# A change to a kernel

A Trainium2 kernel in Tile for eight cores. Each change is traced through the code before it is run; then its result is given, and at the end why.

## The inputs

From the reference program:

~~~python
kernel_name = 'mk_conv_attn_hybrid_d2_conv_nchw768_r2_1fb899'
~~~

The reference program's inputs, by name, type and shape, before any split over the cores:

~~~text
x: bfloat16 [8, 384, 32, 32]
L0_conv_conv_w: bfloat16 [384, 412]
L0_conv_conv_b: bfloat16 [384]
L1_attn_Wq: bfloat16 [384, 384]
L1_attn_Wk: bfloat16 [384, 384]
L1_attn_Wv: bfloat16 [384, 384]
L1_attn_Wo: bfloat16 [384, 384]
L1_attn_bo: bfloat16 [384]
L1_ffn_in_weight: bfloat16 [1536, 384]
L1_ffn_in_bias: bfloat16 [1536]
L1_ffn_out_weight: bfloat16 [1536, 384]
~~~

## The kernel

This version passes the check below.

~~~python
from contextlib import ExitStack
from concourse import mybir
import concourse.bass as bass
from concourse.libnrt import (
    PhysicalAddress,
    get_dma_mask_from_physical,
    logical_to_physical_core_id,
)
BF = mybir.dt.bfloat16
F32 = mybir.dt.float32
ALU = mybir.AluOpType
AF = mybir.ActivationFunctionType
AX = mybir.AxisListType
ET = mybir.EngineType
N = 1024
C = 384
NH = 12
HID = 1536
SCALE = 32 ** (-0.5)
QW = 256
LIMIT = 60.0
SENDS = [(0, 512), (512, 256), (768, 256)]
PIECES = [(ci, j) for ci in range(3) for j in range(3)]
def input_shard_spec():
    return {"x": (("core_a", "core_b", "hbm"), None, None, None)}
def _ap(view, offset, dims):
    return bass.AP(view.tensor, view.offset + offset, [list(view.ap[0])] + dims)
def kernel(tc, ins, outs):
    nc = tc.nc
    out = outs[0]
    pid = nc.sync.partition_id()
    x = ins["x"].rearrange("o (j p) h w -> (o p) j (h w)", p=128)
    V, S, G, PE, SP = nc.vector, nc.scalar, nc.gpsimd, nc.tensor, nc.sync
    with (
        tc.sbuf_pool(name="const", bufs=1) as cp,
        tc.sbuf_pool(name="acts", bufs=1) as ap_,
        tc.sbuf_pool(name="work", bufs=2) as wp,
        tc.sbuf_pool(name="pT", bufs=8) as pp,
        tc.psum_pool(name="ring", bufs=3) as rp,
        tc.psum_pool(name="acc", bufs=1) as accp,
        ExitStack() as es,
    ):
        def ring(dt=F32, name="ring"):
            return rp.tile([128, 2, 512 if dt == F32 else 1024], dt, name=name, tag="ring")
        tail = [False]
        strips = [False]
        def mm(o, lhsT, rhs, start, stop):
            if not strips[0]:
                PE.matmul(o, lhsT=lhsT, rhs=rhs, start=start, stop=stop)
                return
            for h in range(4):
                PE.matmul(o[32 * h:32 * h + 32], lhsT=lhsT[:, 32 * h:32 * h + 32], rhs=rhs, start=start, stop=stop,
                          tile_position=(0, 32 * h))
        def bank(tag, dt=F32):
            if tail[0] and tag == "fb":
                return ring(dt, "tb")[:, 0, :]
            return accp.tile([128, 512 if dt == F32 else 1024], dt, name=tag, tag=tag)
        pro = ExitStack()
        scr = pro.enter_context(tc.sbuf_pool(name="scr", bufs=1))
        S.preload_act_table_set("natural_log_exp_and_others")
        xs = scr.tile([128, 3, N], BF, name="xs")
        SP.dma_start(out=xs[:, 0], in_=x[:, 0])
        S.dma_start(out=xs[:, 1], in_=x[:, 1])
        SP.dma_start(out=xs[:, 2], in_=x[:, 2])
        wc_nat = scr.tile([128, 3, C + 28], BF, name="wc_nat")
        SP.dma_start(out=wc_nat[:], in_=ins["L0_conv_conv_w"].rearrange("(m p) c -> p m c", p=128))
        w_nat = {}
        for nm in ("Wq", "Wk", "Wv"):
            w_nat[nm] = scr.tile([128, 3, C], BF, name=f"{nm}_nat")
            SP.dma_start(out=w_nat[nm][:], in_=ins[f"L1_attn_{nm}"].rearrange("(m p) c -> p m c", p=128))
        bias_nat = cp.tile([18, 128], BF, name="bias_nat")
        SP.dma_start(out=bias_nat[0:3], in_=ins["L0_conv_conv_b"].rearrange("(m p) -> m p", p=128))
        SP.dma_start(out=bias_nat[3:6], in_=ins["L1_attn_bo"].rearrange("(m p) -> m p", p=128))
        SP.dma_start(out=bias_nat[6:18], in_=ins["L1_ffn_in_bias"].rearrange("(m p) -> m p", p=128))
        idf = cp.tile([128, 128], F32, name="idf")
        G.memset(idf[:], 0.0)
        G.affine_select(out=idf[:], in_=idf[:], pattern=[[-1, 128]], compare_op=ALU.not_equal,
                        fill=1.0, base=0, channel_multiplier=1)
        ident = cp.tile([128, 128], BF, name="ident")
        G.tensor_copy(out=ident[:], in_=idf[:])
        gind = scr.tile([128, 3, 32], F32, name="gind")
        G.memset(gind[:], 1.0 / 12)
        for j in range(3):
            G.affine_select(out=gind[:, j], in_=gind[:, j], pattern=[[-12, 32]], compare_op=ALU.is_ge,
                            fill=0.0, base=128 * j, channel_multiplier=1)
            G.affine_select(out=gind[:, j], in_=gind[:, j], pattern=[[12, 32]], compare_op=ALU.is_ge,
                            fill=0.0, base=11 - 128 * j, channel_multiplier=-1)
        gindT = scr.tile([32, C], F32, name="gindT")
        G.memset(gindT[:], 1.0)
        G.affine_select(out=gindT[:], in_=gindT[:], pattern=[[1, C]], compare_op=ALU.is_ge,
                        fill=0.0, base=0, channel_multiplier=-12)
        G.affine_select(out=gindT[:], in_=gindT[:], pattern=[[-1, C]], compare_op=ALU.is_ge,
                        fill=0.0, base=11, channel_multiplier=12)
        onef = cp.tile([128, 128], F32, name="onef")
        G.memset(onef[:], 1.0)
        regs = {}
        mean_w = cp.tile([128, 128], BF, name="mean_w")
        G.memset(mean_w[:], 1.0 / C)
        ones_w = cp.tile([128, 128], BF, name="ones_w")
        G.memset(ones_w[:], 1.0)
        mask = cp.tile([128, 32], BF, name="mask")
        maskf = cp.tile([128, 32], F32, name="maskf")
        G.memset(maskf[:], 0.0)
        for q in range(4):
            G.affine_select(out=maskf[:], in_=maskf[:], pattern=[[-1, 32]], compare_op=ALU.not_equal,
                            fill=1.0, base=-32 * q, channel_multiplier=1)
        G.tensor_copy(out=mask[:], in_=maskf[:])
        hself = cp.tile([128, 4], F32, name="hself")
        G.memset(hself[:], 1.0)
        G.affine_select(out=hself[:], in_=hself[:], pattern=[[-32, 4]], compare_op=ALU.is_ge, fill=0.0, base=0, channel_multiplier=1)
        G.affine_select(out=hself[:], in_=hself[:], pattern=[[32, 4]], compare_op=ALU.is_ge, fill=0.0, base=31, channel_multiplier=-1)
        hsel = cp.tile([128, 4], BF, name="hsel")
        G.tensor_copy(out=hsel[:], in_=hself[:])
        fpad = scr.tile([128, 3, 38, 38], BF, name="fpad")
        G.memset(fpad[:, :, 0:3, :], 0.0)
        G.memset(fpad[:, :, 35:38, :], 0.0)
        G.memset(fpad[:, :, 3:35, 0:3], 0.0)
        G.memset(fpad[:, :, 3:35, 35:38], 0.0)
        invf = scr.tile([13, 104 + N + 104], BF, name="invf")
        G.memset(invf[:, 104 + N:], 0.0)
        corrP = scr.tile([13, 104 + N], BF, name="corrP")
        G.memset(corrP[:, 0:104], 0.0)
        def transpose_w_pe(src):
            pt = ring(BF, "ptw")
            for m in range(3):
                for j in range(3):
                    col = (j % 2) * C + m * 128
                    PE.transpose(pt[:, j // 2, col:col + 128], src[:, m, j * 128:(j + 1) * 128], ident[:])
            return pt
        def ptw_a(dst, pt, cpy):
            cpy(out=dst[:, 0:2, :], in_=pt[:, 0, 0:2 * C].rearrange("p (j c) -> p j c", j=2))
        def ptw_b(dst, pt, cpy):
            cpy(out=dst[:, 2, :], in_=pt[:, 1, 0:C])
        def row_sums(w, m, rs):
            junk = wp.tile([128, C], BF, name="junk", tag="junk")
            S.activation(out=junk[:], in_=w[:, m, :], func=AF.Copy, scale=-1.0 / C, accum_out=rs[:, m:m + 1])
        ms = es.enter_context(tc.manual_schedule(engines={ET.PE, ET.Activation, ET.DVE}))
        st = wp.tile([128, 3, 2, 6], F32, name="st")
        mv = wp.tile([128, 3, 2], F32, name="mv")
        for j in (0, 2):
            for hh in range(2):
                V.bn_stats(out=st[:, j, hh, :], in_=xs[:, j, hh * 512:(hh + 1) * 512])
            V.bn_aggr(out=mv[:, j, :], in_=st[:, j].rearrange("p a b -> p (a b)"))
        f2 = scr.tile([128, 3, N], BF, name="f2")
        S.activation(out=f2[:, 0], in_=xs[:, 1], func=AF.Square, scale=1.0 / 32, accum_out=mv[:, 1, 1:2])
        S.activation(out=f2[:, 1], in_=xs[:, 1], func=AF.Copy, scale=1.0 / 1024, accum_out=mv[:, 1, 0:1])
        sq = wp.tile([128, 2], F32, name="sq")
        m02 = mv[:, 0:3:2, :]
        V.tensor_mul(out=sq[:], in0=m02[:, :, 0], in1=m02[:, :, 0])
        V.tensor_add(out=m02[:, :, 1], in0=m02[:, :, 1], in1=sq[:])
        wcT = scr.tile([128, 3, C], BF, name="wcT")
        ptw = transpose_w_pe(wc_nat)
        pg = bank("fb")
        for j in (1, 0, 2):
            PE.matmul(pg[0:32, 0:2], lhsT=gind[:, j, :], rhs=mv[:, j, :], start=(j == 1), stop=(j == 2))
        rsum = {}
        for nm in ("Wq", "Wk", "Wv"):
            rsum[nm] = cp.tile([128, 3], F32, name=f"rs{nm}")
        def center_w(nm):
            for m in range(3):
                G.tensor_scalar(out=w_nat[nm][:, m, :], in0=w_nat[nm][:, m, :], scalar1=rsum[nm][:, m:m + 1], scalar2=1.0,
                                op0=ALU.add, op1=ALU.mult)
        gs = wp.tile([32, 4], F32, name="gs")
        V.tensor_copy(out=gs[:, 0:2], in_=pg[0:32, 0:2])
        V.tensor_mul(out=gs[:, 2:3], in0=gs[:, 0:1], in1=gs[:, 0:1])
        V.scalar_tensor_tensor(out=gs[:, 2:3], in0=gs[:, 1:2], scalar=1e-5, in1=gs[:, 2:3], op0=ALU.add, op1=ALU.subtract)
        ptw_b(wcT, ptw, V.tensor_copy)
        for m in range(2):
            row_sums(w_nat["Wq"], m, rsum["Wq"])
        S.activation(out=gs[:, 3:4], in_=gs[:, 2:3], func=AF.Ln)
        ab = wp.tile([32, 2], F32, name="ab")
        S.activation(out=ab[:, 0:1], in_=gs[:, 3:4], func=AF.Exp, scale=-0.5)
        V.scalar_tensor_tensor(out=ab[:, 1:2], in0=gs[:, 0:1], scalar=-1.0, in1=ab[:, 0:1], op0=ALU.mult, op1=ALU.mult)
        row_sums(w_nat["Wq"], 2, rsum["Wq"])
        for m in range(3):
            row_sums(w_nat["Wk"], m, rsum["Wk"])
        ptw_a(wcT, ptw, V.tensor_copy)
        center_w("Wq")
        wT = {nm: cp.tile([128, 3, C], BF, name=f"{nm}T") for nm in ("Wq", "Wk", "Wv")}
        center_w("Wk")
        pg2 = bank("pvden")
        for j in range(3):
            PE.matmul(pg2[:, 2 * j:2 * j + 2], lhsT=gindT[:, j * 128:(j + 1) * 128], rhs=ab[:], start=True, stop=True)
        abc = wp.tile([128, 3, 2], F32, name="abc")
        V.tensor_copy(out=abc[:], in_=pg2[:, 0:6].rearrange("p (j t) -> p j t", t=2))
        biasT = cp.tile([128, 18], F32, name="biasT")
        pb = bank("fb", BF)
        PE.transpose(pb[:, 0:18], bias_nat[:], ident[0:18, 0:18])
        S.copy(out=biasT[:], in_=pb[:, 0:18])
        fin = fpad[:, :, 3:35, 3:35]
        for j in range(3):
            V.tensor_scalar(out=fin[:, j], in0=xs[:, j].rearrange("p (r c) -> p r c", c=32), scalar1=abc[:, j, 0:1],
                            scalar2=abc[:, j, 1:2], op0=ALU.mult, op1=ALU.add)
        wcP = scr.tile([128, 3, 128], BF, name="wcP")
        G.memset(wcP[:], 0.0)
        wpv, wnv = wcP[:], wc_nat[:]
        for jj, kk in enumerate((2, 1, 0, 4, 5, 6, 3)):
            G.tensor_copy(out=_ap(wpv, jj, [[128, 3], [32, 4]]), in_=_ap(wnv, C + kk, [[C + 28, 3], [7, 4]]))
        sh = scr.tile([13, 4, 4, 32], BF, name="sh")
        G.memset(sh[:], 0.0)
        shv, idv = sh[:], ident[0:13, :]
        G.tensor_copy(out=_ap(shv, 0, [[129, 3], [32, 3]]), in_=_ap(idv, 0, [[1, 3], [3, 3]]))
        G.tensor_copy(out=_ap(shv, 96, [[129, 3]]), in_=_ap(idv, 10, [[1, 3]]))
        G.tensor_copy(out=_ap(shv, 387, [[32, 3], [1, 3]]), in_=_ap(idv, 0, [[3, 3], [1, 3]]))
        G.tensor_copy(out=_ap(shv, 483, [[1, 3]]), in_=_ap(idv, 10, [[1, 3]]))
        G.tensor_copy(out=_ap(shv, 390, [[32, 4]]), in_=_ap(idv, 9, [[0, 4]]))
        S.activation(out=f2[:, 0], in_=xs[:, 0], func=AF.Square, scale=abc[:, 0, 0:1], bias=abc[:, 0, 1:2])
        ptq = transpose_w_pe(w_nat["Wq"])
        ptw_a(wT["Wq"], ptq, S.copy)
        ptw_b(wT["Wq"], ptq, S.copy)
        for j in (1, 2):
            V.tensor_mul(out=f2[:, j].rearrange("p (r c) -> p r c", c=32), in0=fin[:, j], in1=fin[:, j])
        gsb = scr.tile([128, 8, 152], BF, name="gsb")
        dg = scr.tile([128, 8, 13, 32], BF, name="dg")
        t16 = scr.tile([128, 8, 13, 16], BF, name="t16")
        t8 = scr.tile([128, 8, 13, 8], BF, name="t8")
        t4 = scr.tile([128, 8, 13, 4], BF, name="t4")
        tp = scr.tile([128, 8, 13, 2], BF, name="tp")
        mk = mask[:]
        STEPS = (33, 32, 31, 1)
        def gram(bb):
            pgm = ring(F32, "pgm")
            b0 = 2 * bb
            for b2 in range(2):
                for j in range(3):
                    for q in range(4):
                        r = 4 * (b0 + b2) + q
                        PE.matmul(pgm[32 * q:32 * q + 32, b2, 0:152], lhsT=fpad[:, j, 3 + r, 3:35],
                                  rhs=fpad[:, j, r + 3:r + 7, :].rearrange("p a b -> p (a b)"),
                                  start=(j == 0), stop=(j == 2), tile_position=(0, 32 * q))
            S.copy(out=gsb[:, b0:b0 + 2, :], in_=pgm[:, :, 0:152])
        def pick(b0, nb):
            gv = gsb[:, b0:b0 + nb]
            for r0, n, off, step in ((0, 3, 42, 39), (3, 3, 41, 38), (6, 3, 40, 37), (9, 4, 3, 1)):
                V.tensor_mul(out=dg[:, b0:b0 + nb, r0:r0 + n, :], in0=_ap(gv, off, [[152, nb], [step, n], [1, 32]]),
                             in1=_ap(mk, 0, [[0, nb], [0, n], [1, 32]]))
        def tree(b0, nb):
            src = dg
            for w, dst in ((16, t16), (8, t8), (4, t4), (2, tp)):
                V.tensor_add(out=dst[:, b0:b0 + nb], in0=src[:, b0:b0 + nb, :, 0:w], in1=src[:, b0:b0 + nb, :, w:2 * w])
                src = dst
        lnt = scr.tile([13, N], F32, name="lnt")
        invs = scr.tile([13, N], BF, name="invs")
        gram(0)
        pb2 = bank("fb", BF)
        for m in range(3):
            PE.transpose(pb2[:, m * 128:(m + 1) * 128], wcP[:, m, :], ident[:])
        gram(1)
        wccT = scr.tile([128, C], BF, name="wccT")
        S.copy(out=wccT[:], in_=pb2[:, 0:C])
        pick(0, 2)
        pn = ring(F32, "pn")
        for hh in range(2):
            hs = slice(hh * 512, (hh + 1) * 512)
            for j in range(3):
                PE.matmul(pn[0:13, hh, :], lhsT=ones_w[:, 0:13], rhs=f2[:, j, hh * 512:(hh + 1) * 512], start=(j == 0), stop=(j == 2))
            V.tensor_scalar_max(out=lnt[:, hs], in0=pn[0:13, hh, :], scalar1=1e-24)
            if hh == 0:
                for m in range(2):
                    row_sums(w_nat["Wv"], m, rsum["Wv"])
                gram(2)
                pick(2, 2)
            S.activation(out=lnt[:, hs], in_=lnt[:, hs], func=AF.Ln)
            S.activation(out=invf[:, 104 + hh * 512:104 + (hh + 1) * 512], in_=lnt[:, hs], func=AF.Exp, scale=-0.5)
            if hh == 0:
                gram(3)
        tree(0, 4)
        pick(4, 4)
        tree(4, 4)
        iv = invf[0:1, :]
        for fam, (r0, n, k0, E) in enumerate(((0, 3, 1, SP), (3, 3, 1, SP), (6, 3, 1, S), (9, 4, 0, G))):
            step = STEPS[fam]
            E.dma_start(out=invs[r0:r0 + n, :],
                        in_=bass.AP(iv.tensor, iv.offset + 104 + k0 * step, [list(iv.ap[0]), [step, n], [1, N]]))
        row_sums(w_nat["Wv"], 2, rsum["Wv"])
        center_w("Wv")
        ptk = transpose_w_pe(w_nat["Wk"])
        ptw_a(wT["Wk"], ptk, S.copy)
        ptw_b(wT["Wk"], ptk, S.copy)
        wo_nat = cp.tile([128, 3, C], BF, name="Wo_nat")
        SP.dma_start(out=wo_nat[:], in_=ins["L1_attn_Wo"].rearrange("(m p) c -> p m c", p=128))
        win_nat = cp.tile([128, 12, C], BF, name="win_nat")
        SP.dma_start(out=win_nat[:], in_=ins["L1_ffn_in_weight"].rearrange("(m p) c -> p m c", p=128))
        wout = cp.tile([128, 12, C], BF, name="wout")
        SP.dma_start(out=wout[:], in_=ins["L1_ffn_out_weight"].rearrange("(m p) c -> p m c", p=128))
        t = ap_.tile([128, 3, N], BF, name="t")
        pcA, pcB, pcC = ring(F32, "pcA"), ring(F32, "pcB"), ring(F32, "pcC")
        pcv = {(0, 0): pcA[:, 0, :], (1, 0): pcA[:, 1, :], (0, 1): pcB[:, 0, :], (1, 1): pcB[:, 1, :],
               (2, 0): pcC[:, 0, :], (2, 1): pcC[:, 1, :]}
        def conv_f(m, hh):
            for j in range(3):
                PE.matmul(pcv[m, hh], lhsT=wcT[:, j, m * 128:(m + 1) * 128],
                          rhs=fpad[:, j, 3 + 16 * hh:19 + 16 * hh, 3:35], start=(j == 0), stop=False)
            if m == 2:
                PE.matmul(pcv[m, hh], lhsT=ident[:], rhs=xs[:, m, hh * 512:(hh + 1) * 512], start=False, stop=False)
        corrA = scr.tile([128, N], BF, name="corrA")
        tsq = scr.tile([128, 3, N], BF, name="tsq")
        def corr_raw(hh):
            pc = bank(("pvden", "fb")[hh])
            for b in range(4 * hh, 4 * hh + 4):
                for q in range(2):
                    PE.matmul(pc[0:13, (b % 4) * 128:(b % 4 + 1) * 128], lhsT=tp[:, b, :, q], rhs=ident[:],
                              start=(q == 0), stop=(q == 1))
            hs = slice(hh * 512, (hh + 1) * 512)
            V.tensor_mul(out=corrP[:, 104 + hh * 512:104 + (hh + 1) * 512], in0=pc[0:13, :], in1=invs[:, hs])
        def corr_shift(hh):
            pc = bank(("pvden", "fb")[hh])
            for k in range(4):
                for f in range(4):
                    o = 104 + hh * 512 - (STEPS[f] * (k + 1) if k < 3 else 0)
                    PE.matmul(pc[32 * f:32 * f + 32, :], lhsT=sh[:, k, f, :], rhs=corrP[:, o:o + 512],
                              start=(k == 0), stop=(k == 3), tile_position=(0, 32 * f))
            S.copy(out=corrA[:, hh * 512:(hh + 1) * 512], in_=pc[:])
        def conv_mm(hh):
            hs = slice(hh * 512, (hh + 1) * 512)
            for m in (2, 0, 1):
                PE.matmul(pcv[m, hh], lhsT=wccT[:, m * 128:(m + 1) * 128], rhs=corrA[:, hs], start=False, stop=True)
        def conv_t(hh):
            hs = slice(hh * 512, (hh + 1) * 512)
            S.activation(out=t[:, 2, hs], in_=pcv[2, hh], func=AF.Identity, bias=biasT[:, 2:3])
            for m in (0, 1):
                V.scalar_tensor_tensor(out=t[:, m, hs], in0=pcv[m, hh], scalar=biasT[:, m:m + 1],
                                       in1=xs[:, m, hs], op0=ALU.add, op1=ALU.add)
        def conv_sq(hh):
            hs = slice(hh * 512, (hh + 1) * 512)
            S.activation(out=tsq[:, 2, hs], in_=t[:, 2, hs], func=AF.Square)
            S.activation(out=tsq[:, 0, hs], in_=t[:, 0, hs], func=AF.Square)
            V.tensor_mul(out=tsq[:, 1, hs], in0=t[:, 1, hs], in1=t[:, 1, hs])
        for hh in range(2):
            hs = slice(hh * 512, (hh + 1) * 512)
            V.tensor_mul(out=invs[:, hs], in0=invs[:, hs], in1=invf[:, 104 + hh * 512:104 + (hh + 1) * 512])
        rsum["Win"] = cp.tile([128, 12], F32, name="rsWin")
        for m in range(6):
            row_sums(win_nat, m, rsum["Win"])
        conv_f(0, 0)
        conv_f(1, 0)
        corr_raw(0)
        conv_f(0, 1)
        conv_f(1, 1)
        corr_raw(1)
        conv_f(2, 0)
        corr_shift(0)
        conv_f(2, 1)
        conv_mm(0)
        conv_t(0)
        conv_sq(0)
        corr_shift(1)
        def ln_stats(pm, p2, src, srcsq):
            for j in range(3):
                mm(pm, lhsT=mean_w[:], rhs=src(j), start=(j == 0), stop=(j == 2))
            for j in range(3):
                mm(p2, lhsT=mean_w[:], rhs=srcsq(j), start=(j == 0), stop=(j == 2))
        def ln_var(pm, p2, w, mu_sq):
            mu = wp.tile([128, w], F32, name="ln_mu", tag=f"ln_mu{w}")
            mu_sq(mu[:], pm)
            V.scalar_tensor_tensor(out=mu[:], in0=p2, scalar=1e-5, in1=mu[:], op0=ALU.add, op1=ALU.subtract)
            V.tensor_scalar_max(out=mu[:], in0=mu[:], scalar1=1e-5)
            return mu
        def ln_rstd(dst, mu):
            S.activation(out=mu[:], in_=mu[:], func=AF.Ln)
            S.activation(out=dst, in_=mu[:], func=AF.Exp, scale=-0.5)
        def sq_act(o, i):
            S.activation(out=o, in_=i, func=AF.Square)
        def sq_dve(o, i):
            V.tensor_copy(out=o, in_=i)
            G.tensor_mul(out=o, in0=o, in1=o)
        rstd = ap_.tile([128, N], BF, name="rstd")
        qT = ap_.tile([128, 3, N], BF, name="qT")
        kT = ap_.tile([128, 3, N], BF, name="kT")
        vv = ap_.tile([128, 8, C], BF, name="vv")
        rT = wp.tile([128, 8], F32, name="rT")
        def proj_qk(dst, nm, m, hh, ps):
            hs = slice(hh * 512, (hh + 1) * 512)
            for j in range(3):
                mm(ps, lhsT=wT[nm][:, j, m * 128:(m + 1) * 128], rhs=t[:, j, hs], start=(j == 0), stop=(j == 2))
            V.tensor_mul(out=dst[:, m, hs], in0=ps, in1=rstd[:, hs])
        def mm_v(b, ps):
            for j in range(3):
                mm(ps, lhsT=t[:, j, b * 128:(b + 1) * 128], rhs=wT["Wv"][:, j, :], start=(j == 0), stop=(j == 2))
        def ev_v(b, ps, E):
            if E is S:
                S.activation(out=vv[:, b, :], in_=ps, func=AF.Copy, scale=rT[:, b:b + 1])
            else:
                V.tensor_scalar(out=vv[:, b, :], in0=ps, scalar1=rT[:, b:b + 1], scalar2=None, op0=ALU.mult)
        def rstd_cols(hh, pr):
            for b in range(4 * hh, 4 * hh + 4):
                PE.matmul(pr[:, b:b + 1], lhsT=rstd[0:1, b * 128:(b + 1) * 128], rhs=ones_w[0:1, 0:1], start=True, stop=True)
            V.tensor_copy(out=rT[:, 4 * hh:4 * hh + 4], in_=pr[:, 4 * hh:4 * hh + 4])
        h0, h1 = slice(0, 512), slice(512, 1024)
        quarters = (slice(0, QW), slice(QW, 2 * QW))
        pva = bank("pvden", BF)
        for m in range(3):
            for j in range(2):
                PE.transpose(pva[:, j * C + m * 128:j * C + (m + 1) * 128], w_nat["Wv"][:, m, j * 128:(j + 1) * 128], ident[:])
        pms = ring(F32, "pms")
        ln_stats(pms[:, 0, :], pms[:, 1, :], lambda j: t[:, j, h0], lambda j: tsq[:, j, h0])
        pvb = bank("fb", BF)
        for m in range(3):
            PE.transpose(pvb[:, m * 128:(m + 1) * 128], w_nat["Wv"][:, m, 256:384], ident[:])
        V.tensor_copy(out=wT["Wv"][:, 0:2, :], in_=pva[:, 0:2 * C].rearrange("p (j c) -> p j c", j=2))
        V.tensor_copy(out=wT["Wv"][:, 2, :], in_=pvb[:, 0:C])
        for m in range(6, 8):
            row_sums(win_nat, m, rsum["Win"])
        conv_mm(1)
        mus = []
        for q in quarters:
            mu = wp.tile([128, QW], F32, name="ln_mu", tag="ln_mu")
            sq_act(mu[:], pms[:, 0, q])
            mus.append(mu)
        def var_q(i):
            mu, p2 = mus[i], pms[:, 1, quarters[i]]
            V.scalar_tensor_tensor(out=mu[:], in0=p2, scalar=1e-5, in1=mu[:], op0=ALU.add, op1=ALU.subtract)
            V.tensor_scalar_max(out=mu[:], in0=mu[:], scalar1=1e-5)
        var_q(0)
        conv_t(1)
        pk, pq = bank("pvden"), bank("fb")
        for nm, o in (("Wk", pk[:]), ("Wq", pq[:])):
            for j in range(3):
                PE.matmul(o, lhsT=wT[nm][:, j, 0:128], rhs=t[:, j, h0], start=(j == 0), stop=(j == 2))
        S.activation(out=tsq[:, 2, h1], in_=t[:, 2, h1], func=AF.Square)
        ln_rstd(rstd[:, quarters[0]], mus[0])
        var_q(1)
        pm1 = ring(F32, "pm1")
        for j in range(3):
            PE.matmul(pm1[:, 0, :], lhsT=mean_w[:], rhs=t[:, j, h1], start=(j == 0), stop=(j == 2))
        V.tensor_mul(out=kT[:, 0, quarters[0]], in0=pk[:, quarters[0]], in1=rstd[:, quarters[0]])
        V.tensor_mul(out=qT[:, 0, quarters[0]], in0=pq[:, quarters[0]], in1=rstd[:, quarters[0]])
        S.activation(out=tsq[:, 0, h1], in_=t[:, 0, h1], func=AF.Square)
        V.tensor_mul(out=tsq[:, 1, h1], in0=t[:, 1, h1], in1=t[:, 1, h1])
        ln_rstd(rstd[:, quarters[1]], mus[1])
        V.tensor_mul(out=kT[:, 0, quarters[1]], in0=pk[:, quarters[1]], in1=rstd[:, quarters[1]])
        V.tensor_mul(out=qT[:, 0, quarters[1]], in0=pq[:, quarters[1]], in1=rstd[:, quarters[1]])
        o_sb = ap_.tile([128, 3, N], BF, name="o_sb")
        t2 = ap_.tile([128, 3, N], BF, name="t2")
        n2 = ap_.tile([128, 3, N], BF, name="n2")
        winT = cp.tile([128, 3, HID], BF, name="winT")
        WoT = cp.tile([128, 3, C], BF, name="WoT")
        def scores(c, g, kp):
            units = []
            for hp in range(2):
                units.append(ring(F32, "s"))
            for k2 in range(2):
                kb = 2 * kp + k2
                for h in range(4):
                    PE.matmul(units[h // 2][:, h % 2, k2 * QW:(k2 + 1) * QW],
                              lhsT=kT[32 * h:32 * h + 32, g, kb * 128:(kb + 1) * 128],
                              rhs=qT[32 * h:32 * h + 32, g, c * QW:(c + 1) * QW], start=True, stop=True,
                              tile_position=(32 * h, 0))
            return units
        mid = []
        def exps(units):
            pts = []
            for u in units:
                pt = pp.tile([128, 2, 2, QW], BF, name="pt", tag="pt")
                S.activation(out=pt[:].rearrange("p h k q -> p h (k q)"), in_=u[:], func=AF.Exp, scale=SCALE)
                pts.append(pt)
                if mid and len(pts) == 1:
                    mid.pop(0)()
            return pts
        def pvden(acc, g, kp, pts):
            for k2 in range(2):
                kb = 2 * kp + k2
                for h in range(4):
                    PE.matmul(acc[32 * h:32 * h + 32, 0:QW], lhsT=vv[:, kb, (4 * g + h) * 32:(4 * g + h + 1) * 32],
                              rhs=pts[h // 2][:, h % 2, k2, :], start=(kb == 0), stop=False, tile_position=(0, 32 * h))
                for h in range(4):
                    PE.matmul(acc[32 * h:32 * h + 32, QW:2 * QW], lhsT=ones_w[:, 0:32],
                              rhs=pts[h // 2][:, h % 2, k2, :], start=False, stop=(kb == 7), tile_position=(0, 32 * h))
        def normalise(acc, c, g, last):
            if last:
                rec = wp.tile([128, QW], F32, name="rec", tag="rec")
                S.activation(out=rec[:], in_=acc[:, QW:2 * QW], func=AF.Ln)
                S.activation(out=rec[:], in_=rec[:], func=AF.Exp, scale=-1.0)
                V.tensor_mul(out=o_sb[:, g, c * QW:(c + 1) * QW], in0=acc[:, 0:QW], in1=rec[:])
                return
            pd = wp.tile([128, 2 * QW], F32, name="pd", tag="pd")
            V.tensor_copy(out=pd[:], in_=acc[:])
            def part(k):
                d = pd[:, QW + k * 128:QW + (k + 1) * 128]
                V.reciprocal(out=d, in_=d)
                E = V if g == 2 else G
                E.tensor_mul(out=o_sb[:, g, c * QW + k * 128:c * QW + (k + 1) * 128], in0=pd[:, k * 128:(k + 1) * 128], in1=d)
            def whole():
                d = pd[:, QW:2 * QW]
                S.activation(out=d, in_=d, func=AF.Ln)
                S.activation(out=d, in_=d, func=AF.Exp, scale=-1.0)
                V.tensor_mul(out=o_sb[:, g, c * QW:(c + 1) * QW], in0=pd[:, 0:QW], in1=d)
            later.extend([whole] if c == 3 or (c == 2 and g == 2) else [lambda: part(0), lambda: part(1)])
        def fill_proj():
            def square(nm, g, hh, E):
                w_, src = (0, qT) if nm == "Wq" else (1, kT)
                hs = slice(hh * 512, (hh + 1) * 512)
                E.tensor_mul(out=hid[0][:, 6 * w_ + 2 * g + hh, :], in0=src[:, g, hs], in1=src[:, g, hs])
            for nm, hh in (("Wk", 0), ("Wk", 1), ("Wq", 0)):
                square(nm, 0, hh, G)
            pr = bank("fb")
            rstd_cols(1, pr)
            items = [3, 4, 5, 6, 7, (kT, "Wk", 1, 0), (qT, "Wq", 1, 0), (kT, "Wk", 1, 1), (kT, "Wk", 2, 0), (qT, "Wq", 2, 0),
                     (kT, "Wk", 2, 1), (qT, "Wq", 0, 1), (qT, "Wq", 1, 1), (qT, "Wq", 2, 1)]
            for it in items:
                ps = bank("fb")
                if isinstance(it, int):
                    mm_v(it, ps[:, 0:C])
                    ev_v(it, ps[:, 0:C], V)
                else:
                    proj_qk(*it, ps)
                    square(*it[1:], G)
                yield
        def fill_flag():
            while "proj" not in done:
                yield "blocked"
            nq = wp.tile([128, 2, 12], F32, name="nq")
            for w_ in range(2):
                pn2 = bank("fb")
                for b in range(8):
                    for g in range(3):
                        PE.matmul(pn2[:, b * 12 + 4 * g:b * 12 + 4 * g + 4], lhsT=hid[0][:, 6 * w_ + 2 * g + b // 4, (b % 4) * 128:(b % 4 + 1) * 128],
                                  rhs=hsel[:], start=True, stop=True)
                V.tensor_reduce(out=nq[:, w_, :], in_=pn2[:, 0:96].rearrange("p (b h) -> p h b", h=12), op=ALU.max, axis=AX.X)
                yield
            yield from pause(1)
            pn3 = bank("fb")
            for w_ in range(2):
                PE.transpose(pn3[0:12, w_ * 128:(w_ + 1) * 128], nq[:, w_, :], idf[:])
            nm2 = wp.tile([12, 2], F32, name="nm2")
            V.tensor_reduce(out=nm2[:], in_=pn3[0:12, 0:256].rearrange("p (w t) -> p w t", w=2), op=ALU.max, axis=AX.X)
            bad = wp.tile([12, 1], F32, name="bad")
            V.tensor_mul(out=bad[:], in0=nm2[:, 0:1], in1=nm2[:, 1:2])
            V.tensor_scalar(out=bad[:], in0=bad[:], scalar1=(LIMIT / SCALE) ** 2, scalar2=None, op0=ALU.is_le)
            V.tensor_scalar(out=bad[:], in0=bad[:], scalar1=-1.0, scalar2=1.0, op0=ALU.mult, op1=ALU.add)
            yield from pause(1)
            pf = bank("fb")
            PE.matmul(pf[:, 0:1], lhsT=onef[0:12, :], rhs=bad[:], start=True, stop=True)
            V.tensor_copy(out=mine[:], in_=pf[:, 0:1].to_broadcast([128, 2]))
            yield
            cc.remote_dma_broadcast_einops(every[:], mine[:], remote_sem=cc.sems[len(PIECES)], repeat="R p f -> S p R f")
            cc.wait_inc(cc.sems[len(PIECES)], 16, acquire=[every[:]])
        def exact_chunk(c):
            for g in range(3):
                acc = bank("pvden")
                neg = wp.tile([128, QW], BF, name="neg", tag="neg")
                for h in range(4):
                    r = slice(32 * h, 32 * h + 32)
                    r1 = slice(32 * h, 32 * h + 1)
                    mx = wp.tile([128, 2, 2], F32, name="mx", tag="mx")
                    for qt in range(2):
                        for hh in range(2):
                            sc = bank("fb")
                            q0 = c * QW + qt * 128
                            PE.matmul(sc[:], lhsT=qT[r, g, q0:q0 + 128], rhs=kT[r, g, hh * 512:(hh + 1) * 512],
                                      start=True, stop=True, tile_position=(32 * h, 0))
                            V.tensor_reduce(out=mx[:, qt, hh:hh + 1], in_=sc[:], op=ALU.max, axis=AX.X)
                    mb = wp.tile([128, 2], BF, name="mb", tag="mb")
                    V.tensor_reduce(out=mb[:], in_=mx[:], op=ALU.max, axis=AX.X)
                    pt_ = bank("fb", BF)
                    for qt in range(2):
                        PE.transpose(pt_[0:1, qt * 128:(qt + 1) * 128], mb[:, qt:qt + 1], ident[:])
                    V.tensor_scalar(out=neg[r1, :], in0=pt_[0:1, 0:QW], scalar1=-1.0, scalar2=None, op0=ALU.mult)
                    for kb in range(8):
                        sc = bank("fb")
                        PE.matmul(sc[:, 0:QW], lhsT=kT[r, g, kb * 128:(kb + 1) * 128], rhs=qT[r, g, c * QW:(c + 1) * QW],
                                  start=True, stop=False, tile_position=(32 * h, 0))
                        PE.matmul(sc[:, 0:QW], lhsT=ones_w[r1, :], rhs=neg[r1, :], start=False, stop=True, tile_position=(32 * h, 0))
                        pe_ = wp.tile([128, QW], BF, name="pe_", tag="pe_")
                        S.activation(out=pe_[:], in_=sc[:, 0:QW], func=AF.Exp, scale=SCALE)
                        PE.matmul(acc[r, 0:QW], lhsT=vv[:, kb, (4 * g + h) * 32:(4 * g + h + 1) * 32], rhs=pe_[:],
                                  start=(kb == 0), stop=False, tile_position=(0, 32 * h))
                        PE.matmul(acc[r, QW:2 * QW], lhsT=ones_w[:, 0:32], rhs=pe_[:],
                                  start=False, stop=(kb == 7), tile_position=(0, 32 * h))
                rec = wp.tile([128, QW], F32, name="rec", tag="rec")
                V.reciprocal(out=rec[:], in_=acc[:, QW:2 * QW])
                V.tensor_mul(out=o_sb[:, g, c * QW:(c + 1) * QW], in0=acc[:, 0:QW], in1=rec[:])
        def fill_transpose(dst, src, rows):
            blocks = [(j, m) for j in range(3) for m in range(rows)]
            flat = dst[:].rearrange("p j o -> p (j o)")
            for b0 in range(0, len(blocks), 8):
                pt = bank("fb", BF)
                n = len(blocks[b0:b0 + 8])
                for i, (j, m) in enumerate(blocks[b0:b0 + 8]):
                    PE.transpose(pt[:, i * 128:(i + 1) * 128], src[:, m, j * 128:(j + 1) * 128], ident[:])
                V.tensor_copy(out=flat[:, b0 * 128:(b0 + n) * 128], in_=pt[:, 0:n * 128])
                yield
        def fill_weights():
            yield from fill_transpose(WoT, wo_nat, 3)
        def fill_win():
            yield from fill_transpose(winT, win_nat, 12)
        def where(c):
            for i, (s0, w) in enumerate(SENDS):
                if s0 <= c * QW < s0 + w:
                    return i, slice(c * QW - s0, (c + 1) * QW - s0)
        def fill_pre(c):
            qs = slice(c * QW, (c + 1) * QW)
            ci, cs = where(c)
            while "Wo" not in done:
                yield "blocked"
            for ms in ((0, 1), (2,)):
                po = bank("fb")
                for m in ms:
                    o = po[:, (m % 2) * QW:(m % 2 + 1) * QW]
                    for j in range(3):
                        mm(o, lhsT=WoT[:, j, m * 128:(m + 1) * 128], rhs=o_sb[:, j, qs], start=(j == 0), stop=(j == 2))
                for m in ms:
                    V.scalar_tensor_tensor(out=t2[:, m, qs], in0=po[:, (m % 2) * QW:(m % 2 + 1) * QW], scalar=biasT[:, 3 + m:4 + m],
                                           in1=t[:, m, qs], op0=ALU.add, op1=ALU.add)
                yield
            tq = wp.tile([128, 3, QW], BF, name="tq", tag="tq")
            V.tensor_mul(out=tq[:], in0=t2[:, :, qs], in1=t2[:, :, qs])
            yield from pause(1)
            pms = bank("fb")
            ln_stats(pms[:, 0:QW], pms[:, QW:2 * QW], lambda j: t2[:, j, qs], lambda j: tq[:, j, :])
            st2 = wp.tile([128, 2 * QW], F32, name="st2", tag="st2")
            V.tensor_copy(out=st2[:], in_=pms[:])
            mu = st2[:, 0:QW]
            V.tensor_mul(out=mu[:], in0=mu[:], in1=mu[:])
            V.scalar_tensor_tensor(out=mu[:], in0=st2[:, QW:2 * QW], scalar=1e-5, in1=mu[:], op0=ALU.add, op1=ALU.subtract)
            V.tensor_scalar_max(out=mu[:], in0=mu[:], scalar1=1e-5)
            yield
            if c == 2:
                while "pre1" not in done:
                    yield "blocked"
                for _ in range(2):
                    next(held[0])
                    yield
            else:
                yield from pause(2)
            r2 = wp.tile([128, QW], BF, name="r2", tag="r2")
            ln_rstd(r2[:], mu)
            V.tensor_mul(out=n2[:, :, qs], in0=t2[:, :, qs], in1=_ap(r2[:], 0, [[0, 3], [1, QW]]))
            mark[c] = 0
            if c == 2:
                next(held[0])
                yield
            else:
                yield from pause(1)
            while "win" not in done:
                yield "blocked"
            if c == 1:
                yield from fill_ffn1(c, 0, 3)
                held[:] = [fill_ffn1(c, 3, 6)]
            else:
                yield from fill_ffn1(c, 0, 6)
        def fill_ffn1(c, k0, k1):
            qs = slice(c * QW, (c + 1) * QW)
            ci, cs = where(c)
            h_ = hid[ci]
            for k2 in range(k0, k1):
                ph = spare[0][:, 0, :] if spare and k2 % 2 else bank("fb")
                for i in range(2):
                    k = 2 * k2 + i
                    for j in range(3):
                        mm(ph[:, i * QW:(i + 1) * QW], lhsT=winT[:, j, k * 128:(k + 1) * 128], rhs=n2[:, j, qs],
                           start=(j == 0), stop=(j == 2))
                bv = biasT[:, 6 + 2 * k2:8 + 2 * k2]
                V.tensor_add(out=h_[:, 2 * k2:2 * k2 + 2, cs], in0=ph[:].rearrange("p (k q) -> p k q", k=2), in1=_ap(bv, 0, [[1, 2], [0, QW]]))
                mark[c] += 1
                yield
        def gelu0():
            for k in range(0, 12, 3):
                S.activation(out=hid[0][:, k:k + 3, :], in_=hid[0][:, k:k + 3, :], func=AF.Gelu)
        def fill_out(ci):
            s0, w = SENDS[ci]
            h_ = hid[ci]
            while not ({"pre0", "pre1"} <= done and 2 in mark):
                yield "blocked"
            gelu0()
            burst[0] = 7
            spare.append(ring(F32, "spare"))
            yield
            while mark[2] < 6:
                yield "blocked"
            spare.clear()
            for k in (0, 4, 8):
                S.activation(out=hid[1][:, k:k + 4], in_=hid[1][:, k:k + 4], func=AF.Gelu)
            S.preload_act_table_set("natural_log_exp_and_others")
            for m in range(3):
                py = bank("fb")
                for k in range(12):
                    mm(py[:, 0:w], lhsT=wout[:, k, m * 128:(m + 1) * 128], rhs=h_[:, k, :], start=(k == 0), stop=(k == 11))
                    if k % 3 == 2 and k < 11 and m:
                        yield True
                V.tensor_add(out=yt[ci][:, m, :], in0=py[:, 0:w], in1=t2[:, m, s0:s0 + w])
                send(cc, ci, m)
                yield
        def phys(arm, r):
            return logical_to_physical_core_id(arm.logical - arm.logical % 8 + r, arm.node_id_4, trn_type="TRN2")
        def send(cc, ci, j):
            s0, w = SENDS[ci]
            sem = cc.sems[PIECES.index((ci, j))]
            js = slice(j, j + 1)
            for arm in tc.SwitchCoreId([ET.Pool], n=128):
                r = arm.logical % 8
                dst = phys(arm, 0)
                if r:
                    pa = PhysicalAddress.from_phys(dst)
                    cc.remote_dma(recv[ci][:, r - 1, js], yt[ci][:, js], remote_sem=sem, pid=pa.pnc,
                                  routing_id=pa.rid, dma_engine_mask=get_dma_mask_from_physical(phys(arm, r), dst))
                else:
                    tot = sum(bin(get_dma_mask_from_physical(phys(arm, q), dst)).count("1") for q in range(1, 8))
                    cc.wait_entry_barrier(synchronizes=[recv[0][:]])
                    cc.wait_inc(sem, tot, acquire=[recv[ci][:, :, js]])
            with tc.If(pid == 0):
                SP.dma_start(out=orr[:, 0, js, s0:s0 + w], in_=yt[ci][:, js])
                SP.dma_start(out=orr[:, 1:8, j, s0:s0 + w], in_=recv[ci][:, :, j])
        def pre_tail(c, fill):
            qs = slice(c * QW, (c + 1) * QW)
            ci, cs = where(c)
            po = ring(F32, "po")
            tq = wp.tile([128, 3, QW], BF, name="tq", tag="tq")
            oo = [po[:, m // 2, (m % 2) * QW:(m % 2 + 1) * QW] for m in range(3)]
            for j in range(3):
                if j == 2:
                    fill(1)
                for m in range(3):
                    PE.matmul(oo[m], lhsT=WoT[:, j, m * 128:(m + 1) * 128], rhs=o_sb[:, j, qs], start=(j == 0 and m != 1),
                              stop=(j == 2 and m > 0))
            for m in range(3):
                V.scalar_tensor_tensor(out=t2[:, m, qs], in0=oo[m], scalar=biasT[:, 3 + m:4 + m], in1=t[:, m, qs],
                                       op0=ALU.add, op1=ALU.add)
                S.activation(out=tq[:, m, :], in_=t2[:, m, qs], func=AF.Square)
            fill(1)
            pm = ring(F32, "pm")[:, 0, 0:QW]
            p2 = bank("pvden")[:, 0:QW]
            for j in range(3):
                PE.matmul(pm, lhsT=mean_w[:], rhs=t2[:, j, qs], start=(j == 0), stop=(j == 2))
            fill(1)
            for j in range(3):
                PE.matmul(p2, lhsT=mean_w[:], rhs=tq[:, j, :], start=(j == 0), stop=(j == 2))
            mu = ln_var(pm, p2, QW, sq_act)
            r2 = wp.tile([128, QW], BF, name="r2", tag="r2")
            ln_rstd(r2[:], mu)
            fill(4)
            for j in range(3):
                V.tensor_mul(out=n2[:, j, qs], in0=t2[:, j, qs], in1=r2[:])
            h_ = hid[ci]
            for k4 in range(3):
                ph = ring(F32, "ph")
                for i in range(4):
                    k = 4 * k4 + i
                    o = ph[:, i // 2, (i % 2) * QW:(i % 2 + 1) * QW]
                    for j in range(3):
                        PE.matmul(o, lhsT=winT[:, j, k * 128:(k + 1) * 128], rhs=n2[:, j, qs], start=(j == 0), stop=(j == 2))
                for i in range(4):
                    k = 4 * k4 + i
                    S.activation(out=h_[:, k, cs], in_=ph[:, i // 2, (i % 2) * QW:(i % 2 + 1) * QW], func=AF.Gelu, bias=biasT[:, 6 + k:7 + k])
        def out_tail(ci):
            s0, w = SENDS[ci]
            for m in range(3):
                py = ring(F32, "py")[:, 0, :]
                for k in range(12):
                    PE.matmul(py[:, 0:w], lhsT=wout[:, k, m * 128:(m + 1) * 128], rhs=hid[ci][:, k, :], start=(k == 0), stop=(k == 11))
                    if k in (3, 7):
                        yield
                V.tensor_add(out=yt[ci][:, m, :], in0=py[:, 0:w], in1=t2[:, m, s0:s0 + w])
                send(cc, ci, m)
                yield
        steps = [(c, g, kp) for g in range(3) for c in (0, 1) for kp in range(4)] + [(c, g, kp) for c in (2, 3) for g in range(3) for kp in range(4)]
        units = scores(*steps[0])
        for j in range(3):
            PE.matmul(pm1[:, 1, :], lhsT=mean_w[:], rhs=tsq[:, j, h1], start=(j == 0), stop=(j == 2))
        pr = bank("fb")
        rstd_cols(0, pr)
        mu1 = []
        mid.append(lambda: mu1.append(ln_var(pm1[:, 0, :], pm1[:, 1, :], 512, sq_act)))
        pts = exps(units)
        for b in range(2):
            pv2 = bank(("pvden", "fb")[b])
            mm_v(b, pv2[:, 0:C])
            ev_v(b, pv2[:, 0:C], V)
        units = scores(*steps[1])
        pk1 = bank("pvden")
        for j in range(3):
            PE.matmul(pk1[:], lhsT=wT["Wk"][:, j, 0:128], rhs=t[:, j, h1], start=(j == 0), stop=(j == 2))
        def second_half():
            ln_rstd(rstd[:, h1], mu1[0])
            V.tensor_mul(out=kT[:, 0, h1], in0=pk1[:], in1=rstd[:, h1])
        pv2 = bank("fb")
        mm_v(2, pv2[:, 0:C])
        ev_v(2, pv2[:, 0:C], V)
        mid.append(second_half)
        pro.close()
        late = es.enter_context(tc.sbuf_pool(name="late", bufs=1))
        recv = [late.tile([128, 7, 3, w], BF, name=f"recv{i}") for i, (_, w) in enumerate(SENDS)]
        yt = [late.tile([128, 3, w], BF, name=f"y{i}") for i, (_, w) in enumerate(SENDS)]
        orr = out.rearrange("b (j p) h w -> p b j (h w)", p=128)
        every = late.tile([128, 8, 2], F32, name="every")
        mine = late.tile([128, 2], F32, name="mine")
        yx = late.tile([128, 3, N], BF, name="yx")
        recv_x = nc.dram_tensor("recv_x", [7, 128, 3 * N], BF, kind="Internal")
        hid = [late.tile([128, 12, w], BF, name=f"hid{i}") for i, (_, w) in enumerate(SENDS)]
        def center_win(m):
            G.tensor_scalar(out=win_nat[:, m, :], in0=win_nat[:, m, :], scalar1=rsum["Win"][:, m:m + 1], scalar2=1.0, op0=ALU.add, op1=ALU.mult)
        cur = [0]
        burst = [0]
        spare = []
        held = []
        mark = {}
        def pause(n):
            t0 = cur[0]
            while cur[0] < t0 + n:
                yield "blocked"
        fillers = [(0, fill_proj(), "proj"), (0, fill_flag(), "flag"), (9, fill_weights(), "Wo"), (16, fill_win(), "win")]
        later = []
        holder = []
        done = set()
        with tc.collective(replica_groups=[list(range(8))], shared_outs=[r[:] for r in recv] + [every[:], recv_x.ap()], sems=len(PIECES) + 2) as cc:
            def run_filler(i, n):
                while n > 0:
                    progressed = False
                    for f in list(holder) or [f for f in fillers if f[0] <= i]:
                        r = next(f[1], "end")
                        if r == "blocked":
                            continue
                        progressed = True
                        if r == "end":
                            fillers.remove(f)
                            holder.clear()
                            done.add(f[2])
                        else:
                            n -= 1
                            holder[:] = [f] if r else []
                            if not r:
                                fillers.remove(f)
                                fillers.append(f)
                        break
                    if not progressed:
                        return
            prev = pts
            acc = None
            strips[0] = True
            for i in range(1, len(steps) + 1):
                c, g, kp = steps[i - 1]
                cur[0] = i
                if 2 <= i < 6:
                    row_sums(win_nat, i + 6, rsum["Win"])
                if 4 <= i < 16:
                    center_win(i - 4)
                if i < len(steps):
                    pts = exps(units)
                if i + 1 < len(steps):
                    units = scores(*steps[i + 1])
                n = 2 if i in (2, 4) or i >= 38 else (1.25 if 23 <= i else 1)
                k = int(n * (i + 1)) - int(n * i)
                if k == 2 and i < len(steps) - 2:
                    run_filler(i, 1)
                if kp == 0:
                    acc = bank("pvden")
                pvden(acc, g, kp, prev)
                if kp == 3:
                    normalise(acc, c, g, i == len(steps))
                    if g == 2 and c < 3:
                        fillers.append((i + (2 if c == 2 else 4), fill_pre(c), f"pre{c}"))
                        if c == 1:
                            fillers.append((i, fill_out(0), "out0"))
                prev = pts
                if i < len(steps) - 1:
                    run_filler(i, 1)
                if burst[0]:
                    k, burst[0] = burst[0], 0
                    run_filler(i, k)
                if kp != 3 and later:
                    later.pop(0)()
            while later:
                later.pop(0)()
            tail[0] = True
            strips[0] = False
            o1 = out_tail(1)
            def fill(n):
                for _ in range(n):
                    if fillers:
                        run_filler(1000, 1)
                    else:
                        next(o1, None)
            pre_tail(3, fill)
            while fillers:
                run_filler(1000, 1)
            for _ in o1:
                pass
            for _ in out_tail(2):
                pass
            gi = ap_.tile([1, 2], mybir.dt.int32, name="gi")
            gf = wp.tile([1, 2], F32, name="gf")
            V.tensor_reduce(out=gf[:], in_=every[0:1].rearrange("p r f -> p f r"), op=ALU.add, axis=AX.X)
            V.tensor_copy(out=gi[:], in_=gf[:])
            over = nc.values_load(gi[0:1, 0:1], min_val=0, max_val=96)
            with tc.If(over > 0):
                tail[0] = False
                for c in range(4):
                    exact_chunk(c)
                for c in range(4):
                    for _ in fill_pre(c):
                        cur[0] += 1
                for ci, (s0, w) in enumerate(SENDS):
                    S.activation(out=hid[ci][:], in_=hid[ci][:], func=AF.Gelu)
                    for m in range(3):
                        py = bank("pvden")
                        for k in range(12):
                            PE.matmul(py[:, 0:w], lhsT=wout[:, k, m * 128:(m + 1) * 128], rhs=hid[ci][:, k, :], start=(k == 0), stop=(k == 11))
                        V.tensor_add(out=yx[:, m, s0:s0 + w], in0=py[:, 0:w], in1=t2[:, m, s0:s0 + w])
                for arm in tc.SwitchCoreId([ET.Pool], n=128):
                    r = arm.logical % 8
                    dst = phys(arm, 0)
                    if r:
                        pa = PhysicalAddress.from_phys(dst)
                        cc.remote_dma(recv_x.ap()[r - 1], yx[:].rearrange("p j n -> p (j n)"), remote_sem=cc.sems[len(PIECES) + 1], pid=pa.pnc,
                                      routing_id=pa.rid, dma_engine_mask=get_dma_mask_from_physical(phys(arm, r), dst))
                    else:
                        tot = sum(bin(get_dma_mask_from_physical(phys(arm, q), dst)).count("1") for q in range(1, 8))
                        cc.wait_inc(cc.sems[len(PIECES) + 1], tot, acquire=[recv_x.ap()])
                with tc.If(pid == 0):
                    SP.dma_start(out=orr[:, 0], in_=yx[:])
                    for r in range(7):
                        SP.dma_start(out=orr[:, r + 1], in_=recv_x.ap()[r].rearrange("p (j n) -> p j n", j=3))
~~~

## The check

Each version is built for the chip and then run in the instruction-level simulator with its race detector on. The run must end, and the outputs must be finite and agree with the reference within bounds. A version can fail by a data race, a semaphore race, a deadlock, NaN or inf, wrong values, a read of memory that it has not written, or a refusal by the build. The simulator fills memory that was never written with NaN and refuses most reads of bytes that still belong to an earlier tile. Tile gives a tile its slot at its first write; tiles of one tag take their slots in the order in which the code first writes them, while other ready work may be reordered; a deadlock over slots is found when the kernel is built.

## Change 1, to the kernel above

~~~diff
--- before.py
+++ after.py
@@ -491,13 +491,14 @@
                 w_, src = (0, qT) if nm == "Wq" else (1, kT)
                 hs = slice(hh * 512, (hh + 1) * 512)
                 E.tensor_mul(out=hid[0][:, 6 * w_ + 2 * g + hh, :], in0=src[:, g, hs], in1=src[:, g, hs])
-            for nm, hh in (("Wk", 0), ("Wk", 1), ("Wq", 0)):
-                square(nm, 0, hh, G)
-            pr = bank("fb")
-            rstd_cols(1, pr)
-            items = [3, 4, 5, 6, 7, (kT, "Wk", 1, 0), (qT, "Wq", 1, 0), (kT, "Wk", 1, 1), (kT, "Wk", 2, 0), (qT, "Wq", 2, 0),
+            items = [(kT, "Wk", 1, 0), 3, 4, 5, 6, 7, (qT, "Wq", 1, 0), (kT, "Wk", 1, 1), (kT, "Wk", 2, 0), (qT, "Wq", 2, 0),
                      (kT, "Wk", 2, 1), (qT, "Wq", 0, 1), (qT, "Wq", 1, 1), (qT, "Wq", 2, 1)]
-            for it in items:
+            for n_, it in enumerate(items):
+                if n_ == 1:
+                    for nm, hh in (("Wk", 0), ("Wk", 1), ("Wq", 0)):
+                        square(nm, 0, hh, G)
+                    pr = bank("fb")
+                    rstd_cols(1, pr)
                 ps = bank("fb")
                 if isinstance(it, int):
                     mm_v(it, ps[:, 0:C])
@@ -824,6 +825,7 @@
                         break
                     if not progressed:
                         return
+            run_filler(0, 1)
             prev = pts
             acc = None
             strips[0] = True
~~~

### Trace

1. The hunks in order.
 - `fill_proj`, first lines: the three opening squares and `rstd_cols(1, pr)` no longer run at generator start. They move under `if n_ == 1`.
 - `items`: `(kT, "Wk", 1, 0)` moves from sixth to first place. Tuples, shapes and tag `fb` are the same, and there are still 14 items.
 - Before `prev = pts`: `run_filler(0, 1)` is added. It runs while `strips[0]` is False, outside the step loop, and touches bank `fb`, `kT[:, 1, 0:512]`, `hid[0][:, 8, :]` and the filler rotation.

2. What does the added call select? At `i=0` the filter `f[0] <= i` keeps `(0, fill_proj())` and `(0, fill_flag())`, proj first. `next` enters with `n_ = 0`, skips the guarded block, allocates `ps = bank("fb")`, and takes the tuple branch. It yields None, so `n` becomes 0, `holder` is empty and proj goes to the end: [flag, Wo, win, proj]. Everything called exists: `hid`, `cur`, `done`, `fillers` and `holder` are bound above, and `run_filler` is defined just before the call.

3. Are the operands of `proj_qk(kT, "Wk", 1, 0, ps)` written?
 - The stationary is `wT["Wk"][:, j, 128:256]`, filled by `ptw_a(wT["Wk"], ptk, S.copy)` and `ptw_b`.
 - The moving operand is `t[:, j, 0:512]`, from `conv_t(0)`.
 - The scale is `rstd[:, 0:512]`, written by `ln_rstd(rstd[:, quarters[0]], mus[0])` and by the quarter-1 call.
 - The second half of `rstd` waits in `mid` as `second_half`, but `hh=0` never reads columns 512 up. An item with `hh=1` here would have read unwritten bytes; this one does not.

4. PSUM. The last `fb` tile is `pv2` of block 2, drained by `ev_v(2, pv2[:, 0:C], V)`. PE waits for that drain, which depends only on earlier instructions. `pk1` is still live, but sits in tag `pvden`; the two live `s` units sit in `ring`. Banks stay at 3x2 + 2 = 8. With `strips[0]` False, `mm` issues one matmul to [128, 512] fp32, exactly one bank, with `start` only at `j == 0`. The Trainium skill says a first matmul clears the written bits of its bank in the quadrants written; no other open group shares `fb`.

5. Could the manual order deadlock? PE now has: scores of step 1, `pk1`, `mm_v(2)`, K(1,0), then scores of step 2. DVE has: `ev_v(2)`, the K(1,0) multiply, then the `kT[:, 0, h1]` multiply inside `exps`. The new DVE multiply waits only for the new PE matmuls, and nothing it needs comes from a later instruction. No ring slot is requested by it. No cycle.

6. The GpSimd square. `square("Wk", 1, 0, G)` writes `hid[0][:, 8, :]` from `kT[:, 1, 0:512]`. Both operands are bf16 in SBUF, legal for that engine. `hid[0]` is in pool `late`, over bytes of closed `scr`. Scratch readers such as the `tsq` matmuls into `pm1[:, 1, :]` are all traced before this point, so the dependency runs backwards only. Index 8 is written by no other square: opening ones take 6, 7 and 0.

7. The moved block. The second entry is at `i=1`, after `exps(units)` popped `second_half`. So `rstd[:, h1]` and `kT[:, 0, h1]` are written before `square("Wk", 0, 1, G)` and `rstd_cols(1, pr)` read them. Had the block stayed at generator start, it would have preceded `second_half`. It also precedes items 4 to 7, so `rT[:, 4:8]` is written before `ev_v(4, ...)`. `pr` is drained by the copy to `rT` before `ps` takes `fb`.

8. Does moving K(1,0) ahead delay V blocks? The pre-loop trip absorbs it.
 - `i=1`: block 3.
 - `i=2`: k = 6-4 = 2, so block 4 before `pvden`, 5 after. `pvden` kp=1 reads `vv` 2 and 3, both written.
 - `i=3`: kp=2 reads 4 and 5; then block 6.
 - `i=4`: k=2, so block 7 comes before `pvden` kp=3, which reads 6 and 7. Then Q(1,0).
 The deadline at `i=4` is met exactly as before.

9. Score deadlines. Trips 5 to 8 give K(1,1), K(2,0), Q(2,0), K(2,1). Group 1 is first read by `scores(*steps[8])` at `i=7`; K(1,0) and Q(1,0) exist by 4. `steps[10]` at `i=9` needs K(1,1), done at 5. Group 2 is read at `i=15`, kT second half at `i=17`; done by 8. Query columns from 512 are first read by `steps[24]` at `i=23`. Wo takes slots 9 and 11, so Q(0,1), Q(1,1), Q(2,1) land at 10, 12 and 13.

10. Later fillers. proj ends at `i=14` rather than 15, so flag's two pn2 trips are 14 and 15. Win's transposes take 36 blocks in 5 trips from 16, alongside flag's pauses, and finish by about 21. Before, flag plus win needed 8 trips in 15 to 22. In both versions neither remains active when pre0 becomes eligible at 24, so pre0, pre1, pre2, `held`, `burst` and `spare` keep their trips. All squares still precede flag's reads through `"proj" in done`, and flag's reads precede `fill_ffn1` writing `hid[0]`.

11. `held` count: three nexts (two, then one) against `fill_ffn1(c, 3, 6)`'s three yields. No StopIteration arises.

12. Collectives. The flag broadcast comes at most a step earlier in the trace, with the same semaphore index 9 and the same `wait_inc` of 16. Every core traces the same order, and no semaphore is shared anew.

13. Weighing. No fault survived. The riskiest new access is the early read of `rstd` and `t` before `second_half` has run. It is closed by `hs = slice(hh * 512, (hh + 1) * 512)` with `hh=0`, and the guard `if n_ == 1` keeps the second-half readers after `exps`. The forecast is that the version passes.

Verdict before the run: it passes the check (chance of passing: 94 in 100).

### Result

The version passed the check.

## Why change 1 passed

A near version read memory that it had not written, or went out of bounds:

~~~text
concourse.bass_interp.WorkerFailure: Worker process crashed during simulation: 1 (exit code 1), 2 (exit code 1), 3 (exit code 1), 4 (exit code 1), 5 (exit code 1), 6 (exit code 1), 7 (exit code 1), 8 (exit code 1)
Worker 1 raised RuntimeError: Attempt to read data for sbuf tensor kT_589 (id: 76) accessed memory that's uninitialized
(The other workers' errors are in this exception's `raised`, and on stderr.)
~~~

From that version to this one:

~~~diff
--- before.py
+++ after.py
@@ -492,10 +492,10 @@
                 hs = slice(hh * 512, (hh + 1) * 512)
                 E.tensor_mul(out=hid[0][:, 6 * w_ + 2 * g + hh, :], in0=src[:, g, hs], in1=src[:, g, hs])
-            for nm, hh in (("Wk", 0), ("Wk", 1), ("Wq", 0)):
-                square(nm, 0, hh, G)
             items = [(kT, "Wk", 1, 0), 3, 4, 5, 6, 7, (qT, "Wq", 1, 0), (kT, "Wk", 1, 1), (kT, "Wk", 2, 0), (qT, "Wq", 2, 0),
                      (kT, "Wk", 2, 1), (qT, "Wq", 0, 1), (qT, "Wq", 1, 1), (qT, "Wq", 2, 1)]
             for n_, it in enumerate(items):
                 if n_ == 1:
+                    for nm, hh in (("Wk", 0), ("Wk", 1), ("Wq", 0)):
+                        square(nm, 0, hh, G)
                     pr = bank("fb")
                     rstd_cols(1, pr)
~~~

The fragile place is the first entry into `fill_proj`. The added `run_filler(0, 1)` stands before the step loop, while `second_half` still waits in `mid`. Only `exps(units)` at `i=1` pops it, and only then are `rstd[:, h1]` and `kT[:, 0, h1]` written.

The first entry must therefore read neither `rstd` nor `kT[:, 0]` in columns 512 to 1023. Item `(kT, "Wk", 1, 0)` obeys this: with `hh=0` it reads `t` and `rstd` in columns 0 to 511, then squares the `kT` group 1 half it has just written. The readers of the second half, `square("Wk", 0, 1, G)` and `rstd_cols(1, pr)`, sit under `if n_ == 1`. That is the second entry, at `i=1` after `exps`.

The near version guarded `rstd_cols` but left the three squares at generator start. Its message names `kT` as uninitialized. The read is `src[:, g, hs]` with `g=0, hh=1`: the moved squares are the only lines that differ, and the other two squares read halves already written.

The rule comes from the code and the message: a read traced before its writer gets no dependency on that writer. In the kernel before the change the squares could stand at generator start, because the first `next` came at `i=1`.

On a chip. No chip run of this version is shown, and a pass in the simulator leaves that open.

The trace in hindsight. The forecast was right. Step 7 decided it: it places the second entry after `exps(units)` popped `second_half` and states what would have happened had the block stayed at generator start, which is what the near version's run shows for `kT`. Step 3 closed the early item by its `hh=0` columns.

Recounted: one item before the loop, then 1, 2, 1, 2, one each at 5 to 8, and one each at 10, 12 and 13 make 14. Flag and win then fill 14 to 21, where they filled 15 to 22 before. The rotation also differs: before the change win took 16 and 18 and flag took 15, 17 and 21, so the broadcast was traced at 23; now flag takes 14, 15 and 19, and the broadcast is traced at 21.

One statement is false: step 12 says that the flag broadcast comes at most a step earlier in the trace, but it comes two steps earlier. The slip does not touch the verdict, since flag still starts only after `"proj" in done` and every core traces the same order. The pass settles the doubts about PE and DVE order in step 5 and the slot timing in steps 8 to 10, for the simulator only.

To carry over. When a generator's first `next` is moved ahead of a deferred callback, check everything the generator runs before its first yield, its opening statements included, against what that callback writes.
